# Attention sweep: edge-row loads and gathers split in four parts, setup memsets shared with GpSimd, and the score transpose moved into the next pipeline step on TensorE

A Trainium2 kernel in raw Bass, reviewed for correctness before it was run.

## The reference

~~~python
import numpy as np
import jax
import jax.numpy as jnp
def _softmax(x, axis=-1):
    return jax.nn.softmax(x, axis=axis)
def _gelu(x):
    return jax.nn.gelu(x, approximate=True)
def _silu(x):
    return jax.nn.silu(x)
def _sigmoid(x):
    return jax.nn.sigmoid(x)
def _layernorm(x, axis=-1, eps=1e-05):
    m = jnp.mean(x, axis=axis, keepdims=True)
    v = jnp.var(x, axis=axis, keepdims=True)
    return (x - m) / jnp.sqrt(v + eps)
def _scatter_add(tgt, idx, src, axis=0):
    return tgt.at[idx].add(src)
def _segment_sum(src, seg, n):
    return jax.ops.segment_sum(src, seg, n)
kernel_name = 'mk_gnn_preln_d2_gnn_r8_34df1c'
def setup_inputs(seed: int=0):
    np.random.seed(seed)
    _w = jnp.asarray
    def _rec_inputs():
        import jax
        import jax.numpy as jnp
        _gk = jax.random.key(seed)
        x = -0.0003713 + 1 * jax.random.normal(jax.random.fold_in(_gk, 1), (12500, 128), jnp.float32)
        src = jax.random.randint(jax.random.fold_in(_gk, 2), (200000,), 0, 12500, jnp.int32)
        dst = jnp.minimum((12500 * jax.random.uniform(jax.random.fold_in(_gk, 3), (200000,)) ** 2.0).astype(jnp.int32), 99999)
        _o = jnp.argsort(dst, stable=True)
        src = src[_o]
        dst = dst[_o]
        edge_attr_128 = 0.00013283 + 1.0001 * jax.random.normal(jax.random.fold_in(_gk, 12), (200000, 128), jnp.float32)
        edge_weight1 = jax.random.uniform(jax.random.fold_in(_gk, 14), (200000, 1), jnp.float32, 0.0, 0.999998)
        return (x, src, dst, edge_attr_128, edge_weight1)
    x, src, dst, edge_attr_128, edge_weight1 = _rec_inputs()
    def _L0_gnn_setup():
        import jax, jax.numpy as jnp
        import numpy as np
        N_NODES = 12500
        N_EDGES = 200000
        D = 128
        key = jax.random.key(seed)
        ks = jax.random.split(key, 6)
        feat = jax.random.normal(ks[0], (N_NODES, D), dtype=jnp.float32)
        src = jax.random.randint(ks[1], (N_EDGES,), 0, N_NODES, dtype=jnp.int32)
        dst = jax.random.randint(ks[2], (N_EDGES,), 0, N_NODES, dtype=jnp.int32)
        eps = jnp.zeros((1,), dtype=jnp.float32)
        scale = 1.0 / np.sqrt(D)
        W1 = jax.random.normal(ks[3], (D, D), dtype=jnp.float32) * scale
        b1 = jnp.zeros((D,), dtype=jnp.float32)
        W2 = jax.random.normal(ks[4], (D, D), dtype=jnp.float32) * scale
        b2 = jnp.zeros((D,), dtype=jnp.float32)
        return {'feat': feat, 'src': src, 'dst': dst, 'eps': eps, 'W1': W1, 'b1': b1, 'W2': W2, 'b2': b2}
    _L0_gnn_all = _L0_gnn_setup()
    _L0_gnn_in = {k: v for k, v in _L0_gnn_all.items() if k in ('eps', 'W1', 'b1', 'W2', 'b2')}
    del _L0_gnn_all
    def _L1_gnn_setup():
        import jax, jax.numpy as jnp
        import numpy as np
        N_NODES = 12500
        N_EDGES = 75000
        D = 128
        DE = 128
        EPS_LN = 1e-05
        EPS_SM = 1e-16
        key = jax.random.key(seed)
        ks = jax.random.split(key, 12)
        x = jax.random.normal(ks[0], (N_NODES, D), jnp.float32)
        edge_index = jax.random.randint(ks[1], (2, N_EDGES), 0, N_NODES, dtype=jnp.int64)
        edge_type = jax.random.uniform(ks[2], (N_EDGES, 1), jnp.float32)
        edge_vector = jax.random.normal(ks[3], (N_EDGES, DE), jnp.float32)
        s_t = 1.0 / np.sqrt(D + DE)
        s = 1.0 / np.sqrt(D)
        Wt = jax.random.normal(ks[4], (D + DE, D), jnp.float32) * s_t
        bt = jnp.zeros((D,), jnp.float32)
        Wq = jax.random.normal(ks[5], (D, D), jnp.float32) * s
        bq = jnp.zeros((D,), jnp.float32)
        Wk = jax.random.normal(ks[6], (D, D), jnp.float32) * s
        bk = jnp.zeros((D,), jnp.float32)
        Wv = jax.random.normal(ks[7], (D, D), jnp.float32) * s
        bv = jnp.zeros((D,), jnp.float32)
        gamma = jnp.ones((D,), jnp.float32)
        beta = jnp.zeros((D,), jnp.float32)
        return {'x': x, 'edge_index': edge_index, 'edge_type': edge_type, 'edge_vector': edge_vector, 'gamma': gamma, 'beta': beta, 'Wt': Wt, 'bt': bt, 'Wq': Wq, 'bq': bq, 'Wk': Wk, 'bk': bk, 'Wv': Wv, 'bv': bv}
    _L1_gnn_all = _L1_gnn_setup()
    _L1_gnn_in = {k: v for k, v in _L1_gnn_all.items() if k in ('gamma', 'beta', 'Wt', 'bt', 'Wq', 'bq', 'Wk', 'bk', 'Wv', 'bv')}
    del _L1_gnn_all
    return {'x': x, 'src': src, 'dst': dst, 'edge_attr_128': edge_attr_128, 'edge_weight1': edge_weight1, 'L0_gnn_eps': _L0_gnn_in['eps'], 'L0_gnn_W1': _L0_gnn_in['W1'], 'L0_gnn_b1': _L0_gnn_in['b1'], 'L0_gnn_W2': _L0_gnn_in['W2'], 'L0_gnn_b2': _L0_gnn_in['b2'], 'L1_gnn_gamma': _L1_gnn_in['gamma'], 'L1_gnn_beta': _L1_gnn_in['beta'], 'L1_gnn_Wt': _L1_gnn_in['Wt'], 'L1_gnn_bt': _L1_gnn_in['bt'], 'L1_gnn_Wq': _L1_gnn_in['Wq'], 'L1_gnn_bq': _L1_gnn_in['bq'], 'L1_gnn_Wk': _L1_gnn_in['Wk'], 'L1_gnn_bk': _L1_gnn_in['bk'], 'L1_gnn_Wv': _L1_gnn_in['Wv'], 'L1_gnn_bv': _L1_gnn_in['bv']}
def reference(x, src, dst, edge_attr_128, edge_weight1, L0_gnn_eps, L0_gnn_W1, L0_gnn_b1, L0_gnn_W2, L0_gnn_b2, L1_gnn_gamma, L1_gnn_beta, L1_gnn_Wt, L1_gnn_bt, L1_gnn_Wq, L1_gnn_bq, L1_gnn_Wk, L1_gnn_bk, L1_gnn_Wv, L1_gnn_bv):
    import jax
    import jax.numpy as jnp
    def _L0_gnn_ref(feat, src, dst, eps, W1, b1, W2, b2):
        import jax, jax.numpy as jnp
        import numpy as np
        N_NODES = 12500
        N_EDGES = 200000
        D = 128
        msgs = feat[src]
        neigh = jax.ops.segment_sum(msgs, dst, num_segments=N_NODES)
        rst = (1.0 + eps[0]) * feat + neigh
        h = jax.nn.relu(rst @ W1 + b1)
        h = h @ W2 + b2
        return jax.nn.relu(h)
    def _L1_gnn_ref(x, edge_index, edge_type, edge_vector, gamma, beta, Wt, bt, Wq, bq, Wk, bk, Wv, bv):
        import jax, jax.numpy as jnp
        import numpy as np
        N_NODES = 12500
        N_EDGES = 75000
        D = 128
        DE = 128
        EPS_LN = 1e-05
        EPS_SM = 1e-16
        d_sqrt = jnp.sqrt(jnp.asarray(D, x.dtype))
        residual = x
        mu = jnp.mean(x, axis=-1, keepdims=True)
        var = jnp.var(x, axis=-1, keepdims=True)
        h = (x - mu) / jnp.sqrt(var + EPS_LN) * gamma + beta
        src, dst = (edge_index[0], edge_index[1])
        x_j = h[src]
        x_i = h[dst]
        t = jax.nn.gelu(jnp.concatenate([x_j, edge_vector], axis=1) @ Wt + bt, approximate=False)
        q = x_i @ Wq + bq
        k = t @ Wk + bk
        attn = jnp.sum(k * q, axis=-1, keepdims=True)
        attn = attn * edge_type / d_sqrt
        m = jax.ops.segment_max(attn, dst, num_segments=N_NODES)
        e = jnp.exp(attn - m[dst])
        s = jax.ops.segment_sum(e, dst, num_segments=N_NODES)
        a = e / (s[dst] + EPS_SM)
        msg = a * (t @ Wv + bv)
        aggr = jax.ops.segment_sum(msg, dst, num_segments=N_NODES)
        return residual + jax.nn.gelu(aggr, approximate=False)
    edge_index = jnp.stack([src, dst])
    h = jnp.maximum(_layernorm(x, axis=-1), 0.0)
    x = x + _L0_gnn_ref(h, src, dst, L0_gnn_eps, L0_gnn_W1, L0_gnn_b1, L0_gnn_W2, L0_gnn_b2)
    h = jnp.maximum(_layernorm(x, axis=-1), 0.0)
    x = x + _L1_gnn_ref(h, edge_index, edge_weight1, edge_attr_128, L1_gnn_gamma, L1_gnn_beta, L1_gnn_Wt, L1_gnn_bt, L1_gnn_Wq, L1_gnn_bq, L1_gnn_Wk, L1_gnn_bk, L1_gnn_Wv, L1_gnn_bv)
    return x
_drawn_inputs = setup_inputs
def setup_inputs(seed=0):
    import zlib
    import numpy as np
    out = dict(_drawn_inputs(seed))
    spreads = {'L0_gnn_b1': (0.0, 0.8),
     'L0_gnn_b2': (0.0, 0.609),
     'L1_gnn_gamma': (1.0, 0.6),
     'L1_gnn_beta': (0.0, 0.8),
     'L1_gnn_bt': (0.0, 0.8),
     'L1_gnn_bq': (0.0, 0.8),
     'L1_gnn_bk': (0.0, 2.0),
     'L1_gnn_bv': (0.0, 0.8)}
    factors = {'edge_attr_128': 4.338, 'edge_weight1': 8.0, 'L1_gnn_Wq': 8.0, 'L1_gnn_Wk': 8.0}
    for name, (base, spread) in spreads.items():
        noise = np.random.default_rng([zlib.crc32(name.encode()), seed]).standard_normal(out[name].shape)
        drawn = base * np.exp(spread * noise) if base else spread * noise
        out[name] = jnp.asarray(drawn.astype(out[name].dtype))
    for name, factor in factors.items():
        out[name] = (out[name] * factor).astype(out[name].dtype)
    return out
~~~

## The kernel before

This version passed the check below.

Parts that the change does not touch are left out, as marked.

~~~python
from contextlib import ExitStack
import numpy as np
import concourse.bass as bass
from concourse import mybir
from concourse.alu_op_type import AluOpType as ALU
F32 = mybir.dt.float32
I32 = mybir.dt.int32
BF16 = mybir.dt.bfloat16
ACT = mybir.ActivationFunctionType
AX = mybir.AxisListType
P = 128
D = 128
N = 12500
E = 200000
WIN = 40
SUB = 2
BLOCK = P * SUB
BPC = 8
CHUNK = BPC * BLOCK
COLS = BPC * SUB
NCH = -(-E // CHUNK)
NBLK = NCH * BPC
QUADS = COLS // 4
CW = BPC * WIN
SPAN = 264
BIG = 1e30
FAR = 1e38
TILES = -(-(N + WIN) // P)
NP = TILES * P
WIDE = 96
QSPAN = SPAN - WIN + WIDE
NW = -(-(N + QSPAN) // P) * P
GT = 7
GROUPS = TILES // GT
GN = GT * P
HALF = GN // 2
PB = 112
KB = NBLK // PB
LN_EPS = 1e-5
SM_EPS = 1e-16
PEEL = 4
TAIL = E - (NCH - 1) * CHUNK
TAIL_BLOCKS = TAIL // BLOCK
TAIL_PARTS = (TAIL - TAIL_BLOCKS * BLOCK) // SUB
assert TILES % (2 * GT) == 0 and NBLK % PB == 0 and NCH % 4 == 2 and TAIL % SUB == 0 and HALF <= 512
def wait(eng, sem, value):
    if isinstance(value, int) and value <= 0:
        return
    eng.wait_ge(sem, value)
class Chunk:
    def __init__(self, base, n):
# ... lines 52 to 79 left out
def build_gnn(nc, a):
    with ExitStack() as ctx:
        def sb(name, shape, dt=F32):
            return ctx.enter_context(nc.sbuf_tensor(name, shape, dt))
        h0 = nc.dram_tensor("h0_rows", [NP, D], F32, kind="Internal").ap()
        res = nc.dram_tensor("residual_rows", [NP, D], F32, kind="Internal").ap()
        arow = nc.dram_tensor("source_rows", [NP, D], F32, kind="Internal").ap()
        qk = nc.dram_tensor("qk_cols", [D, NW], F32, kind="Internal").ap()
        ck = nc.dram_tensor("qk_bias_cols", [1, NW], F32, kind="Internal").ap()
        fades = nc.dram_tensor("fades", [2, SPAN], F32, kind="Internal").ap()
        ew = nc.dram_tensor("edge_products", [NCH, P, COLS * D], F32, kind="Internal").ap()
        first = nc.dram_tensor("first_starts", [1, NBLK + NCH], F32, kind="Internal").ap()
# ... lines 92 to 109 left out
        span = nc.values_load(g["span"][0:1, 0:1], min_val=0, max_val=N)
        gin_sweeps(nc, a, g, h0, ew, first, span)
        node_mid(nc, a, g, res, arow, qk, ck)
        with nc.sbuf_tensor("rows", [33, NW], F32) as rows:
            g["rows"] = rows
            attention_sweeps(nc, a, g, arow, ew, qk, ck, fades, first, span)
            node_end(nc, a, g, res)
class Stage:
    def __init__(self, nc, ctx, name):
        self.nc, self.ctx, self.name, self.sems = nc, ctx, name, []
    def sb(self, name, shape, dt=F32):
        return self.ctx.enter_context(self.nc.sbuf_tensor(f"{self.name}_{name}", shape, dt))
    def two(self, name, shape, dt=F32):
        return [self.sb(f"{name}{j}", shape, dt) for j in range(2)]
    def ps(self, name, shape=(P, 512)):
        return self.ctx.enter_context(self.nc.psum_tensor(f"{self.name}_{name}", list(shape), F32))
    def sem(self, name):
        s = self.ctx.enter_context(self.nc.semaphore(f"{self.name}_{name}"))
        self.sems.append(s)
        return s
    def sem2(self, name):
        return [self.sem(f"{name}_{j}") for j in range(2)]
    def clear(self):
        self.nc.all_engine_barrier()
# ... lines 134 to 136 left out
def constants(nc, a, g):
    with ExitStack() as ctx:
        st = Stage(nc, ctx, "constants")
        iota_i = st.sb("iota_i", [P, WIN], I32)
        zeroed, identity_ready, iota_ready = st.sem("zeroed"), st.sem("identity_ready"), st.sem("iota_ready")
        eps_in, ones_ready, float_ready = st.sem("eps_in"), st.sem("ones_ready"), st.sem("float_ready")
        block = ctx.enter_context(nc.Block())
        @block.sync
        def _(sp):
            sp.dma_start(g["eps1"][:, :], a["eps"].to_broadcast([P, 1])).then_inc(eps_in, 16)
        @block.gpsimd
        def _(gp):
            gp.memset(g["ident"][:, :], 0.0).then_inc(zeroed, 1)
            gp.iota(iota_i[:, :], pattern=[[1, WIN]], base=0, channel_multiplier=0).then_inc(iota_ready, 1)
            gp.wait_ge(zeroed, 1)
            gp.affine_select(out=g["ident"][:, :], in_=g["ident"][:, :], compare_op=ALU.not_equal, fill=1.0,
                             base=0, pattern=[[-1, P]], channel_multiplier=1).then_inc(identity_ready, 1)
            gp.wait_ge(identity_ready, 1)
        @block.vector
        def _(v):
# ... lines 157 to 163 left out
NORM_STEPS = ("stats", "held", "means", "var", "std", "rstd", "shift")
def norm_steps(st, name):
    return {**{k: st.sem(f"{name}_{k}") for k in NORM_STEPS}, "spare": st.sb(name + "_spare", [1, 1])}
def norm_moments(v, x, m, s, G):
    for t in range(GT):
        v.bn_stats(m["stats"][:, t, :], x[:, t, :]).then_inc(s["stats"], 1)
    wait(v, s["stats"], (G + 1) * GT)
    wait(v, s["held"], G)
    v.tensor_tensor(s["spare"][:, :], m["eps"][0:1, 0:1], m["eps"][0:1, 0:1], ALU.mult).then_inc(s["held"], 1)
    for t in range(GT):
        v.bn_aggr(m["mv"][:, t, :], m["stats"][:, t, :]).then_inc(s["means"], 1)
# ... lines 175 to 189 left out
def node_norm(nc, a, g, h0):
    with ExitStack() as ctx:
# ... lines 192 to 196 left out
        s = norm_steps(st, "n")
        h_ready, hT_ready, acc_ready = st.sem("h_ready"), st.sem("hT_ready"), st.sem("acc_ready")
        x_rows = a["x"].rearrange("(g t p) d -> g p t d", t=GT, p=P)
        h_rows = h0.rearrange("(g t p) d -> g p t d", t=GT, p=P)
# ... lines 201 to 265 left out
def edge_tables(nc, a, g, first):
    with ExitStack() as ctx:
# ... lines 268 to 274 left out
        low_ps, high_ps = st.ps("low_ps", (P, 1024)), st.ps("high_ps", (P, 1024))
        dst_in, blocks_in = st.sem("dst_in"), st.sem("blocks_in")
        low_ready, high_ready, low_turned = st.sem("low_ready"), st.sem("high_ready"), st.sem("low_turned")
        high_turned, copied, chunks_ready = st.sem("high_turned"), st.sem("copied"), st.sem("chunks_ready")
        latest_ready, start_ready, tables_ready = st.sem("latest_ready"), st.sem("start_ready"), st.sem("tables_ready")
        start_out = st.sem("start_out")
        by_chunk = lambda x: x.rearrange("p (c b) -> p c b", b=BPC)
        st.clear()
# ... lines 283 to 291 left out
        def _(v):
# ... lines 293 to 298 left out
            v.wait_ge(high_turned, 1)
            for half in range(2):
                at, n = 4 * PB * half, min(KB - 4 * half, 4) * PB
                v.tensor_copy(low_row[0:1, at:at + n], low_ps[0:1, 512 * half:512 * half + n]).then_inc(copied, 1)
                v.tensor_copy(high_row[0:1, at:at + n], high_ps[0:1, 512 * half:512 * half + n]).then_inc(copied, 1)
            v.wait_ge(copied, 4)
            v.tensor_reduce(chunk_low[:, :], by_chunk(low_row[:, :]), AX.X, ALU.min).then_inc(chunks_ready, 1)
# ... lines 306 to 326 left out
def first_windows(nc, g, first, name):
    with nc.semaphore(name) as copied, nc.Block() as block:
# ... lines 329 to 332 left out
def next_windows(nc, g, st, s):
    bank = s["bank"]
    half = NBLK // 2
    with nc.Block() as block:
        @block.vector
        def _(v):
# ... lines 339 to 347 left out
            for k in range(2):
                v.tensor_tensor(g["rel"][:, k * half:(k + 1) * half, :], g["dst"][:, k * half:(k + 1) * half, :],
                                bank[k][:, 0:half].unsqueeze(2).to_broadcast([P, half, SUB]),
                                ALU.subtract).then_inc(s["tables"], 1)
            v.wait_ge(s["tables"], 5)
        @block.tensor
        def _(pe):
            pe.wait_ge(s["capped"], 1)
            for k in range(2):
                pe.matmul(bank[k][:, 0:half], g["ones"][0:1, :], g["capped"][0:1, k * half:(k + 1) * half],
                          start=True, stop=True).then_inc(s["spread"], 1)
def onehot_op(v, g, out, c, op=ALU.is_equal):
# ... lines 360 to 370 left out
def inside(eng, reg):
    return eng.snap(reg, min_val=0, max_val=SPAN - WIN)
def hold(gp, g, held, c):
    wait(gp, held, c)
    gp.tensor_tensor(g["spare"][0:1, 0:1], g["ones"][0:1, 0:1], g["ones"][0:1, 0:1], ALU.mult).then_inc(held, 1)
def gather_chunk(gp, idx, rows, out, done, op=ALU.bypass, cols=range(COLS)):
    for k in cols:
        gp.indirect_dma_start(out=out[:, k, :], out_offset=None, in_=rows[:, :], compute_op=op,
                              in_offset=bass.IndirectOffsetOnAxis(ap=idx[:, k:k + 1], axis=0)).then_inc(done, 16)
def gin_sweeps(nc, a, g, h0, ew, first, span):
    with ExitStack() as ctx:
        st = Stage(nc, ctx, "gin")
# ... lines 383 to 405 left out
        with nc.Fori(0, span + 1, WIN):
            st.clear()
            next_windows(nc, g, st, w)
            with nc.Block() as block:
                @block.sync
                def _(sp):
                    def step(f, bk):
                        if not f:
                            return
                        c, h, j = f.c, f.h, f.j
                        wait(sp, gathered[j], 16 * COLS * h)
                        sp.dma_start(idx[j][:, :], src[bass.ds(c, 1)].rearrange("a p k -> p (a k)")).then_inc(idx_in[j], 16)
                        wait(sp, turned, QUADS * (c - 1))
# ... lines 419 to 429 left out
                    over_chunks(sp, step)
                @block.gpsimd
                def _(gp):
                    def step(f, bk):
                        if f:
                            wait(gp, idx_in[f.j], 16 * (f.h + 1))
                            wait(gp, sums_ready, f.c - 1)
                            hold(gp, g, held, f.c)
                            gather_chunk(gp, idx[f.j], h0, hs[f.j], gathered[f.j])
                    over_chunks(gp, step)
                @block.tensor
                def _(pe):
# ... lines 442 to 455 left out
                    def add_rows(bk):
                        c, h, j = bk.c, bk.h, bk.j
                        wait(pe, gathered[j], 16 * COLS * (h + 1))
                        wait(pe, hot_ready, c + 1)
                        wait(pe, added, (c - 1) * BPC)
                        for b in range(BPC):
                            for k in range(b * SUB, (b + 1) * SUB):
# ... lines 463 to 476 left out
                def _(act):
                    def step(f, bk):
# ... lines 479 to 493 left out
                        wait(act, ew_sb, QUADS * (f.c + 1))
                        act.dma_start(ew[bass.ds(f.c, 1)].rearrange("a p n -> p (a n)"),
                                      ews[f.j][:, :, :].rearrange("p k d -> p (k d)")).then_inc(ew_out[f.j], 16)
                    over_chunks(act, step)
# ... lines 498 to 500 left out
                def _(v):
                    def step(f, bk):
# ... lines 503 to 505 left out
                        if bk:
                            load_bases(v, dve_regs, g, bk.c)
                            for b in range(BPC):
                                at = window(v, dve_regs[b])
                                if b == 0:
                                    wait(v, sums_ready, bk.c + 1)
                                wait(v, added, bk.c * BPC + b)
                                v.tensor_tensor(g["acc"][:, bass.ds(at, WIN)], g["acc"][:, bass.ds(at, WIN)],
                                                sums[bk.j][:, b * WIN:(b + 1) * WIN], ALU.add).then_inc(added, 1)
                    over_chunks(v, step)
                    v.wait_ge(added, NCH * BPC)
def node_mid(nc, a, g, res, arow, qk, ck):
    with ExitStack() as ctx:
        st = Stage(nc, ctx, "node_mid")
        W = {k: st.sb("w_" + k, [P, D]) for k in ("W1", "W2", "Wt", "Wq", "WkT", "b2", "bt")}
# ... lines 521 to 525 left out
        pb = [st.ps(f"pb{u}", (P, 1024)) for u in range(2)]
        weights_in = st.sem("weights_in")
        x_in, r_out, a_out, q_out = st.sem2("x_in"), st.sem2("r_out"), st.sem2("a_out"), st.sem2("q_out")
        s1 = norm_steps(st, "s1")
        s2 = norm_steps(st, "s2")
        names = ("u_ps", "u_sb", "y_ps", "y_sb", "x1", "h2", "r", "hn", "t_ps", "hT", "a_ps", "a_sb",
                 "q_ps", "q_sb", "k_ps", "c_ps", "k_sb", "c_sb")
        s = {k: st.sem("m_" + k) for k in names}
        st.clear()
        block = ctx.enter_context(nc.Block())
# ... lines 536 to 539 left out
        flat = lambda t: t[:, :, :].rearrange("p t d -> p (t d)")
        one = lambda rows, G: rows[bass.ds(G, 1)].rearrange("a p t d -> p (a t) d")
        def pairs(eng, steps, behind):
            def both(f, i):
# ... lines 544 to 588 left out
        def _(pe):
            pe.wait_ge(weights_in, 16 * n_weights)
            def halves(out, u, lhsT, rhs, sem):
                for h in range(2):
                    mm = pe.matmul(out[0:lhsT.shape[1], 512 * h:512 * h + HALF], lhsT, rhs(h), start=True, stop=True)
                mm.then_inc(sem, 1)
            def by_tile(out, lhs, rhs, sem):
                for t in range(GT):
                    mm = pe.matmul(out[:, t * P:(t + 1) * P], lhs[:, t, :], rhs[:, :], start=True, stop=True)
                mm.then_inc(sem, 1)
            def first(G, i, u):
                wait(pe, s["c_sb"], G - 3)
# ... lines 601 to 697 left out
def attention_sweeps(nc, a, g, arow, ew, qk, ck, fades, first, span):
    with ExitStack() as ctx:
        st = Stage(nc, ctx, "attention")
        acc, rows = g["acc"], g["rows"]
        wgt = st.sb("wgt", [P, NBLK * SUB])
        idx = st.two("idx", [P, COLS], I32)
        t = [st.sb(f"t{k}", [P, COLS, D]) for k in range(4)]
        tT = st.two("tT", [P, 512])
        qw, cw = st.two("qw", [P, QSPAN]), st.two("cw", [P, SPAN])
        zeros = st.sb("zeros", [1, QSPAN], BF16)
        miss, attn = st.sb("miss", [P, COLS, WIN]), st.sb("attn", [P, COLS])
        biased, below = st.sb("biased", [P, COLS, WIN]), st.sb("below", [P, COLS, WIN])
        masked = st.two("masked", [P, COLS, WIN])
        xm = st.sb("xm", [P, CW])
        bm = st.sb("bm", [2 * WIN, BPC // 2])
        mnew, mdiff = st.sb("mnew", [1, SPAN]), st.sb("mdiff", [1, SPAN])
        fade_row, fade = st.two("fade_row", [1, SPAN]), st.two("fade", [P, SPAN])
        e_hot = st.two("e_hot", [P, COLS, WIDE])
        tT_ps = [st.ps(f"tT_ps{k}") for k in range(2)]
        sc_ps = st.ps("sc_q", (P, 1024))
        xm_bank, row_bank = st.ps("xm_bank"), st.ps("row_bank")
        sum_ps, tot_ps = st.ps("sum_ps"), st.ps("tot_ps")
        w = {"bank": [xm_bank, row_bank],
             "capped": st.sem("w_capped"), "tables": st.sem("w_tables"), "spread": st.sem("w_spread")}
        setup, held = st.sem("setup"), st.sem("held")
        idx_in, qw_in, fade_in, fade_out = (st.sem2(x) for x in ("idx_in", "qw_in", "fade_in", "fade_out"))
        gathered = [st.sem(f"gathered_{k}") for k in range(4)]
        ew_in = [[st.sem(f"ew_in_{k}_{r}") for r in range(2)] for k in range(4)]
        names = ("t_sb", "tT_ps", "tT_sb", "sc_q", "miss", "biased", "prod", "score", "attn", "masked", "xm", "xm_ps",
                 "bm", "bm_ps", "mold", "raised", "mnew_ps", "mdiff", "kept", "fade", "below", "e_hot",
                 "t_used", "sums_ps", "faded", "added", "sfaded", "sadded")
        s = {k: st.sem("a_" + k) for k in names}
        src = a["src_chunks"]
        sp_reg, last_reg, mid_reg = (e.alloc_register(x) for e, x in (
            (nc.sync, "att_sp"), (nc.vector, "att_last"), (nc.vector, "att_mid")))
        block_regs = [nc.vector.alloc_register(f"att_block{b}") for b in range(BPC)]
        pe_regs = [[nc.tensor.alloc_register(f"att_pe{k}_{b}") for b in range(BPC)] for k in range(4)]
        half = COLS // 2
        with nc.Block() as block:
            @block.sync
            def _(sp):
                sp.dma_start(wgt[:, :], a["wgt_cols"]).then_inc(setup, 16)
                sp.wait_ge(s["added"], 1)
                sp.dma_start(qk[:, NP:NW], acc[:, 0:NW - NP]).then_inc(setup, 16)
                sp.dma_start(ck[:, NP:NW], acc[0:1, 0:NW - NP]).then_inc(setup, 16)
                sp.wait_ge(setup, 48)
            @block.vector
            def _(v):
                v.memset(acc[:, :], 0.0).then_inc(s["added"], 1)
                v.memset(rows[0:1, :], -BIG).then_inc(s["added"], 1)
                v.memset(rows[32:33, :], 0.0).then_inc(s["added"], 1)
                v.memset(zeros[:, :], 0.0).then_inc(s["added"], 1)
                for j in range(2):
                    v.memset(e_hot[j][:, :, :], 0.0).then_inc(s["added"], 1)
                v.wait_ge(s["added"], 6)
        first_windows(nc, g, first, "copied_att")
        with nc.Fori(0, span + 1, WIN):
            st.clear()
            next_windows(nc, g, st, w)
            with nc.Block() as block:
                @block.sync
                def _(sp):
                    def loads(f):
                        c, h, j = f.c, f.h, f.j
                        load_span(sp, sp_reg, g, c)
                        k, uses = f.two_before
                        wait(sp, gathered[k], 16 * COLS * uses)
                        sp.dma_start(idx[j][:, :], src[bass.ds(c, 1)].rearrange("a p k -> p (a k)")).then_inc(idx_in[j], 16)
                        for r in range(2):
                            wait(sp, s["t_used"], 2 * (c - 4) + r + 1)
                            sp.dma_start(t[f.k][:, r * half:(r + 1) * half, :].rearrange("p k d -> p (k d)"),
                                         ew[bass.ds(c, 1), :, r * half * D:(r + 1) * half * D].rearrange(
                                             "a p n -> p (a n)")).then_inc(ew_in[f.k][r], 16)
                        wait(sp, s["sc_q"], QUADS * (c - 1))
                        at = window(sp, sp_reg)
                        sp.dma_start(qw[j][:, :], qk[:, bass.ds(at, QSPAN)]).then_inc(qw_in[j], 16)
                        wait(sp, s["biased"], BPC * (c - 1))
                        at = window(sp, sp_reg)
                        sp.dma_start(cw[j][:, :], ck[:, bass.ds(at, SPAN)].to_broadcast([P, SPAN])).then_inc(qw_in[j], 16)
                    def spread_fade(bk):
                        c, h, j = bk.c, bk.h, bk.j
                        wait(sp, fade_out[j], 16 * (h + 1))
                        sp.dma_start(fade[j][:, :], fades[j:j + 1, :].to_broadcast([P, SPAN])).then_inc(fade_in[j], 16)
                    def step(f, mid, late, last):
                        if f:
                            loads(f)
                        if last:
                            spread_fade(last)
                    over_stages(sp, step)
                @block.gpsimd
                def _(gp):
                    def step(f, bk):
                        if f:
                            wait(gp, idx_in[f.j], 16 * (f.h + 1))
                            for r in range(2):
                                wait(gp, ew_in[f.k][r], 16 * (f.g + 1))
                                hold(gp, g, held, 2 * f.c + r)
                                gather_chunk(gp, idx[f.j], arow, t[f.k], gathered[f.k], ALU.add,
                                             range(r * half, (r + 1) * half))
                    over_chunks(gp, step)
                @block.tensor
                def _(pe):
                    def turn_gelu(f, q):
                        c, h, j = f.c, f.h, f.j
                        wait(pe, s["t_sb"], QUADS * c + q + 1)
                        wait(pe, s["tT_sb"], QUADS * c + q - 1)
                        for k in range(4):
                            mm = pe.transpose(tT_ps[q % 2][:, k * P:(k + 1) * P], t[f.k][:, 4 * q + k, :], g["ident"][:, :])
                        mm.then_inc(s["tT_ps"], 1)
                    def scores(f, q):
                        c, h, j = f.c, f.h, f.j
                        if q == 0:
                            wait(pe, qw_in[j], 32 * (h + 1))
                            wait(pe, s["biased"], BPC * c)
                        wait(pe, s["tT_sb"], QUADS * c + q + 1)
                        for n in range(4 * q, 4 * q + 4):
                            if n % SUB == 0:
                                off = inside(pe, pe_regs[f.k][n // SUB])
                            o = 512 * (n // half) + (n % half) * WIN
                            mm = pe.matmul(sc_ps[:, o:o + WIDE], tT[q % 2][:, (n % 4) * P:(n % 4 + 1) * P],
                                           qw[j][:, bass.ds(off, WIDE)], start=True, stop=True)
                        mm.then_inc(s["sc_q"], 1)
                    def turn_scores(bk):
                        c = bk.c
                        wait(pe, s["xm"], c + 1)
# ... lines 823 to 829 left out
                        wait(pe, s["bm"], c + 1)
                        wait(pe, s["below"], BPC * c)
                        for k in range(BPC // 2):
                            mm = pe.matmul(row_bank[0:1, k * 2 * WIN:(k + 1) * 2 * WIN], bm[:, k:k + 1],
                                           g["ident"][0:2 * WIN, 0:2 * WIN], start=True, stop=True)
                        mm.then_inc(s["bm_ps"], 1)
                    def spread_running(bk):
                        wait(pe, s["raised"], BPC * (bk.c + 1))
                        pe.matmul(row_bank[:, 0:SPAN], g["ones"][0:1, :], mnew[:, :], start=True, stop=True).then_inc(s["mnew_ps"], 1)
                    def sums(bk):
                        c, h, j = bk.c, bk.h, bk.j
                        wait(pe, s["e_hot"], c + 1)
                        wait(pe, s["added"], c)
                        wait(pe, s["sadded"], c)
                        pe.matmul(sum_ps[:, 0:QSPAN], zeros[0:1, 0:P], zeros[:, :], start=True, stop=True, skip_group_check=True)
                        pe.matmul(tot_ps[0:33, 0:SPAN], zeros[0:1, 0:33], zeros[:, 0:SPAN], start=True, stop=True, skip_group_check=True)
                        for b in range(BPC):
                            off = inside(pe, pe_regs[bk.k][b])
                            for k in range(b * SUB, (b + 1) * SUB):
                                mm = pe.matmul(sum_ps[:, bass.ds(off, WIDE)], t[bk.k][:, k, :], e_hot[j][:, k, :],
                                               start=False, stop=True, skip_group_check=True)
                            if (b + 1) % (BPC // 2) == 0:
                                mm.then_inc(s["t_used"], 1)
                        for b in range(BPC):
                            off = inside(pe, pe_regs[bk.k][b])
                            for k in range(b * SUB, (b + 1) * SUB):
                                mm = pe.matmul(tot_ps[0:33, bass.ds(off, WIN)], g["ones"][:, 0:33], e_hot[j][:, k, 0:WIN],
                                               start=False, stop=True, skip_group_check=True)
                        mm.then_inc(s["sums_ps"], 1)
                    def step(f, mid, late, last):
                        if f:
                            load_offsets(pe, pe_regs[f.k], g, f.c)
                            turn_gelu(f, 0)
                            turn_gelu(f, 1)
                            scores(f, 0)
                        if mid:
                            spread_maxima(mid)
                        if f:
                            turn_gelu(f, 2)
                            scores(f, 1)
                            turn_gelu(f, 3)
                            scores(f, 2)
                            scores(f, 3)
                        if mid:
                            spread_running(mid)
                        if late:
                            sums(late)
                        if f:
                            turn_scores(f)
                    over_stages(pe, step)
                @block.scalar
                def _(act):
                    def gelu(f, q):
                        if q == 0:
                            wait(act, gathered[f.k], 16 * COLS * (f.g + 1))
                        x = t[f.k][:, 4 * q:4 * q + 4, :]
                        act.activation(x, x, ACT.Gelu).then_inc(s["t_sb"], 1)
                    def copy_tT(f, q):
                        wait(act, s["tT_ps"], QUADS * f.c + q + 1)
                        wait(act, s["sc_q"], QUADS * f.c + q - 1)
                        act.activation(tT[q % 2][:, :], tT_ps[q % 2][:, :], ACT.Copy).then_inc(s["tT_sb"], 1)
                    def exps(bk):
                        c, h, j = bk.c, bk.h, bk.j
                        wait(act, s["mdiff"], c + 1)
                        wait(act, fade_out[j], 16 * h)
                        act.activation(fade_row[j][:, :], mdiff[:, :], ACT.Exp).then_inc(s["fade"], 1)
                        wait(act, s["below"], BPC * (c + 1))
                        wait(act, s["sums_ps"], c - 1)
                        act.activation(e_hot[j][:, :, 0:WIN], below[:, :, :], ACT.Exp).then_inc(s["e_hot"], 1)
                        wait(act, s["fade"], c + 1)
                        wait(act, fade_in[j], 16 * h)
                        wait(act, s["sadded"], c - 1)
                        act.dma_start(fades[j:j + 1, :], fade_row[j][:, :]).then_inc(fade_out[j], 16)
                    def step(f, mid, late, last):
                        if f:
                            gelu(f, 0)
# ... lines 906 to 911 left out
                            copy_tT(f, 3)
                        if mid:
                            exps(mid)
                    over_stages(act, step)
                @block.vector
                def _(v):
# ... lines 918 to 922 left out
                    def score(f):
                        c, h, j = f.c, f.h, f.j
                        load_offsets(v, block_regs, g, c)
                        for b in range(BPC):
# ... lines 927 to 930 left out
                            if b % (BPC // 2) == 0:
                                wait(v, s["sc_q"], QUADS * c + (QUADS // 2 if b == 0 else QUADS))
                            cols, o = slice(b * SUB, (b + 1) * SUB), 512 * (b * SUB // half) + b * SUB % half * WIN
                            v.tensor_tensor(biased[:, cols, :], sc_ps[:, o:o + SUB * WIN].rearrange("p (s n) -> p s n", s=SUB),
                                            cw[j][:, bass.ds(off, WIN)].unsqueeze(1).to_broadcast([P, SUB, WIN]),
# ... lines 936 to 942 left out
                        wait(v, s["score"], c + 1)
                        v.tensor_tensor(attn[:, :], attn[:, :], wgt[:, bass.ds(c * COLS, COLS)],
                                        ALU.mult).then_inc(s["attn"], 1)
                        wait(v, s["attn"], c + 1)
                        wait(v, s["below"], BPC * (c - 1))
                        v.scalar_tensor_tensor(masked[j][:, :, :], miss[:, :, :], -FAR,
                                               attn[:, :].unsqueeze(2).to_broadcast([P, COLS, WIN]),
                                               ALU.mult, ALU.add).then_inc(s["masked"], 1)
                        wait(v, s["masked"], c + 1)
# ... lines 952 to 954 left out
                    def add_sums(last):
                        c, h, j = last.c, last.h, last.j
                        load_span(v, last_reg, g, c)
                        at = window(v, last_reg)
                        nodes, total = acc[:, bass.ds(at, SPAN)], rows[32:33, bass.ds(at, SPAN)]
                        wait(v, fade_in[j], 16 * (h + 1))
                        wait(v, s["added"], c)
                        v.tensor_tensor(nodes, nodes, fade[j][:, :], ALU.mult).then_inc(s["faded"], 1)
                        wait(v, s["sadded"], c)
                        v.tensor_tensor(total, total, fade[j][32:33, :], ALU.mult).then_inc(s["sfaded"], 1)
                        wait(v, s["sums_ps"], c + 1)
                        wait(v, s["faded"], c + 1)
                        v.tensor_tensor(nodes, nodes, sum_ps[:, 0:SPAN], ALU.add).then_inc(s["added"], 1)
                        wait(v, s["sfaded"], c + 1)
                        v.tensor_tensor(total, total, tot_ps[32:33, 0:SPAN], ALU.add).then_inc(s["sadded"], 1)
                    def block_maxima(bk):
                        c = bk.c
# ... lines 972 to 975 left out
                    def raise_maxima(bk):
                        c = bk.c
                        load_span(v, mid_reg, g, c)
                        top = rows[0:1, bass.ds(window(v, mid_reg), SPAN)]
                        load_offsets(v, block_regs, g, c)
                        wait(v, s["kept"], c)
# ... lines 982 to 993 left out
                        wait(v, s["mdiff"], c + 1)
                        v.tensor_tensor(top, top, mnew[:, :], ALU.max).then_inc(s["kept"], 1)
                    def below_maxima(bk):
                        c, h, j = bk.c, bk.h, bk.j
                        for b in range(BPC):
                            off = inside(v, block_regs[b])
                            if b == 0:
                                wait(v, s["mnew_ps"], c + 1)
                                wait(v, s["e_hot"], c)
                            cols = slice(b * SUB, (b + 1) * SUB)
                            v.tensor_tensor(below[:, cols, :], masked[j][:, cols, :],
                                            row_bank[:, bass.ds(off, WIN)].unsqueeze(1).to_broadcast([P, SUB, WIN]),
                                            ALU.subtract).then_inc(s["below"], 1)
                    def step(f, mid, late, last):
                        if last:
                            add_sums(last)
                        if f:
                            misses(f)
                        if mid:
                            block_maxima(mid)
                            raise_maxima(mid)
                        if mid:
                            below_maxima(mid)
                        if f:
                            score(f)
                    over_stages(v, step)
                    v.wait_ge(s["added"], NCH)
                    v.wait_ge(s["sadded"], NCH)
                    v.wait_ge(s["kept"], NCH)
def node_end(nc, a, g, res):
    with ExitStack() as ctx:
        st = Stage(nc, ctx, "node_end")
        wv, bv = st.sb("wv", [P, D]), st.sb("bv_rows", [P, D])
        tc, gl, rr, oo = (st.two("e_" + k, [P, GT, D]) for k in ("tc", "gl", "rr", "oo"))
        sr = st.two("e_s", [1, GN])
        num = st.two("e_num", [P, GT, D])
        total, den, rden = st.two("e_total", [P, GT]), st.two("e_den", [P, GT]), st.two("e_rden", [P, GT])
        pv = [st.ps(f"pv{u}", (P, 1024)) for u in range(2)]
        pd = [st.ps(f"pd{u}") for u in range(2)]
        names = ("tc", "sr", "pv", "total", "den", "rden", "num", "gl", "oo")
        s = {k: st.sem("e_" + k) for k in names}
        weights_in, r_in, o_out = st.sem("ew_in"), st.sem2("er_in"), st.sem2("eo_out")
        r_rows = res.rearrange("(g t p) d -> g p t d", t=GT, p=P)
        o_rows = a["out"].rearrange("(g t p) d -> g p t d", t=GT, p=P)
        one = lambda rows, G: rows[bass.ds(G, 1)].rearrange("a p t d -> p (a t) d")
        st.clear()
        block = ctx.enter_context(nc.Block())
# ... lines 1041 to 1062 left out
        def _(act):
            def take(G, i, u):
                wait(act, s["pv"], G - 1)
                act.activation(tc[u][:, :, :].rearrange("p t d -> p (t d)"), g["acc"][:, bass.ds(G * GN, GN)],
                               ACT.Copy).then_inc(s["tc"], 1)
                act.activation(sr[u][0:1, :], g["rows"][32:33, bass.ds(G * GN, GN)], ACT.Copy).then_inc(s["sr"], 1)
            def gelu(G, i, u):
                wait(act, s["num"], (G + 1) * GT)
# ... lines 1071 to 1113 left out
def kernel(x, src, dst, edge_attr_128, edge_weight1, L0_gnn_eps, L0_gnn_W1, L0_gnn_b1, L0_gnn_W2, L0_gnn_b2,
# ... lines 1115 to 1124 left out
    arrays = {
        "x": np.pad(np.asarray(x), ((0, NP - N), (0, 0))),
        "src_chunks": np.ascontiguousarray(chunked(src, 0).reshape(NCH, P, COLS)),
        "dst_cols": cols(chunked(dst, N)),
        "dst_blocks": dst_pad.reshape(NBLK, BLOCK),
# ... lines 1130 to 1139 left out
    a = {k: nc.dram_tensor("in_" + k, list(v.shape), mybir.dt.from_np(v.dtype), kind="ExternalInput").ap()
         for k, v in arrays.items()}
    a["out"] = nc.dram_tensor("out_rows", [NP, D], F32, kind="ExternalOutput").ap()
# ... lines 1143 to 1146 left out
~~~

## The change

The attention sweep should overlap better. Each chunk's edge rows are loaded, gathered onto and released in four parts of four columns instead of two halves, so a buffer starts refilling sooner. TensorE no longer ends a chunk by waiting for VectorE's block maxima. It transposes those maxima in the next step, after the first transpose of the new chunk. Some of the one-time zeroing moves from VectorE to GpSimd so that the two run side by side.

~~~diff
--- before.py
+++ after.py
@@ -26,8 +26,9 @@
 BIG = 1e30
 FAR = 1e38
 TILES = -(-(N + WIN) // P)
 NP = TILES * P
+PARTS = 4
 WIDE = 96
 QSPAN = SPAN - WIN + WIDE
 NW = -(-(N + QSPAN) // P) * P
 GT = 7
@@ -721,9 +722,9 @@
              "capped": st.sem("w_capped"), "tables": st.sem("w_tables"), "spread": st.sem("w_spread")}
         setup, held = st.sem("setup"), st.sem("held")
         idx_in, qw_in, fade_in, fade_out = (st.sem2(x) for x in ("idx_in", "qw_in", "fade_in", "fade_out"))
         gathered = [st.sem(f"gathered_{k}") for k in range(4)]
-        ew_in = [[st.sem(f"ew_in_{k}_{r}") for r in range(2)] for k in range(4)]
+        ew_in = [[st.sem(f"ew_in_{k}_{r}") for r in range(PARTS)] for k in range(4)]
         names = ("t_sb", "tT_ps", "tT_sb", "sc_q", "miss", "biased", "prod", "score", "attn", "masked", "xm", "xm_ps",
                  "bm", "bm_ps", "mold", "raised", "mnew_ps", "mdiff", "kept", "fade", "below", "e_hot",
                  "t_used", "sums_ps", "faded", "added", "sfaded", "sadded")
         s = {k: st.sem("a_" + k) for k in names}
@@ -731,8 +732,9 @@
         sp_reg, last_reg, mid_reg = (e.alloc_register(x) for e, x in (
             (nc.sync, "att_sp"), (nc.vector, "att_last"), (nc.vector, "att_mid")))
         block_regs = [nc.vector.alloc_register(f"att_block{b}") for b in range(BPC)]
         pe_regs = [[nc.tensor.alloc_register(f"att_pe{k}_{b}") for b in range(BPC)] for k in range(4)]
+        pc = COLS // PARTS
         half = COLS // 2
         with nc.Block() as block:
             @block.sync
             def _(sp):
@@ -744,13 +746,17 @@
             @block.vector
             def _(v):
                 v.memset(acc[:, :], 0.0).then_inc(s["added"], 1)
                 v.memset(rows[0:1, :], -BIG).then_inc(s["added"], 1)
-                v.memset(rows[32:33, :], 0.0).then_inc(s["added"], 1)
                 v.memset(zeros[:, :], 0.0).then_inc(s["added"], 1)
+                v.wait_ge(s["added"], 3)
+            @block.gpsimd
+            def _(gp):
+                gp.memset(rows[32:33, :], 0.0).then_inc(s["sadded"], 1)
                 for j in range(2):
-                    v.memset(e_hot[j][:, :, :], 0.0).then_inc(s["added"], 1)
-                v.wait_ge(s["added"], 6)
+                    gp.wait_ge(s["sadded"], j + 1)
+                    gp.memset(e_hot[j][:, :, :], 0.0).then_inc(s["sadded"], 1)
+                gp.wait_ge(s["sadded"], 3)
         first_windows(nc, g, first, "copied_att")
         with nc.Fori(0, span + 1, WIN):
             st.clear()
             next_windows(nc, g, st, w)
@@ -762,12 +768,12 @@
                         load_span(sp, sp_reg, g, c)
                         k, uses = f.two_before
                         wait(sp, gathered[k], 16 * COLS * uses)
                         sp.dma_start(idx[j][:, :], src[bass.ds(c, 1)].rearrange("a p k -> p (a k)")).then_inc(idx_in[j], 16)
-                        for r in range(2):
-                            wait(sp, s["t_used"], 2 * (c - 4) + r + 1)
-                            sp.dma_start(t[f.k][:, r * half:(r + 1) * half, :].rearrange("p k d -> p (k d)"),
-                                         ew[bass.ds(c, 1), :, r * half * D:(r + 1) * half * D].rearrange(
+                        for r in range(PARTS):
+                            wait(sp, s["t_used"], PARTS * (c - 4) + r + 1)
+                            sp.dma_start(t[f.k][:, r * pc:(r + 1) * pc, :].rearrange("p k d -> p (k d)"),
+                                         ew[bass.ds(c, 1), :, r * pc * D:(r + 1) * pc * D].rearrange(
                                              "a p n -> p (a n)")).then_inc(ew_in[f.k][r], 16)
                         wait(sp, s["sc_q"], QUADS * (c - 1))
                         at = window(sp, sp_reg)
                         sp.dma_start(qw[j][:, :], qk[:, bass.ds(at, QSPAN)]).then_inc(qw_in[j], 16)
@@ -788,13 +794,13 @@
                 def _(gp):
                     def step(f, bk):
                         if f:
                             wait(gp, idx_in[f.j], 16 * (f.h + 1))
-                            for r in range(2):
+                            for r in range(PARTS):
                                 wait(gp, ew_in[f.k][r], 16 * (f.g + 1))
-                                hold(gp, g, held, 2 * f.c + r)
+                                hold(gp, g, held, PARTS * f.c + r)
                                 gather_chunk(gp, idx[f.j], arow, t[f.k], gathered[f.k], ALU.add,
-                                             range(r * half, (r + 1) * half))
+                                             range(r * pc, (r + 1) * pc))
                     over_chunks(gp, step)
                 @block.tensor
                 def _(pe):
                     def turn_gelu(f, q):
@@ -847,9 +853,9 @@
                             off = inside(pe, pe_regs[bk.k][b])
                             for k in range(b * SUB, (b + 1) * SUB):
                                 mm = pe.matmul(sum_ps[:, bass.ds(off, WIDE)], t[bk.k][:, k, :], e_hot[j][:, k, :],
                                                start=False, stop=True, skip_group_check=True)
-                            if (b + 1) % (BPC // 2) == 0:
+                            if (b + 1) % (BPC // PARTS) == 0:
                                 mm.then_inc(s["t_used"], 1)
                         for b in range(BPC):
                             off = inside(pe, pe_regs[bk.k][b])
                             for k in range(b * SUB, (b + 1) * SUB):
@@ -859,8 +865,11 @@
                     def step(f, mid, late, last):
                         if f:
                             load_offsets(pe, pe_regs[f.k], g, f.c)
                             turn_gelu(f, 0)
+                        if mid:
+                            turn_scores(mid)
+                        if f:
                             turn_gelu(f, 1)
                             scores(f, 0)
                         if mid:
                             spread_maxima(mid)
@@ -873,10 +882,8 @@
                         if mid:
                             spread_running(mid)
                         if late:
                             sums(late)
-                        if f:
-                            turn_scores(f)
                     over_stages(pe, step)
                 @block.scalar
                 def _(act):
                     def gelu(f, q):
@@ -1011,9 +1018,8 @@
                             misses(f)
                         if mid:
                             block_maxima(mid)
                             raise_maxima(mid)
-                        if mid:
                             below_maxima(mid)
                         if f:
                             score(f)
                     over_stages(v, step)
~~~

## The check

The check is the build for the chip, then a run in the instruction-level simulator with its race detector on. The run must end, and the outputs must be finite and agree with the reference within bounds. The ways it can end:

A. it passes
B. a data race: two accesses to the same memory (SBUF, PSUM or DRAM) that nothing orders, a PSUM bank conflict among them
C. a semaphore race: a wait that different increments can meet, or an increment or clear that is not ordered with a wait and can change what the wait sees
D. deadlock or hang: instructions wait on each other for ever, whether the build finds the cycle, the simulator stops, or the run times out
E. NaN or inf turns up in an output or on the way
F. wrong values: finite, but they differ from the reference by more than the check allows
G. a read of memory that was never written or still holds another tile's data, or an access out of bounds
H. the build refuses the kernel: no space, an operand or instruction that the hardware rules do not allow, or a check of the builder such as low-precision accumulation
I. the chip stops the program with an error

## The review, before the run

**Part counts.** `COLS` is 16, so `pc` is 4 and `BPC // PARTS` is 2. In `sums`, `(b + 1) % 2 == 0` increments `t_used` after b = 1, 3, 5, 7, which is after columns 3, 7, 11, 15. That makes four increments per chunk.
- SP waits for `PARTS * (c - 4) + r + 1`. Part r of chunk c therefore waits until part r of chunk c-4 has been read by its last matmul. The gelu and the transposes of c-4 come earlier still.
- For c < 4 the value is at most 0 and `wait` skips it.
- The source slice `r * pc * D:(r + 1) * pc * D` matches `t[f.k][:, r * pc:(r + 1) * pc, :]`.

**`ew_in`.** There is one semaphore per (k, r) and one DMA per use. The wait is `16 * (f.g + 1)`, and no two loads in flight share a semaphore. The stage now holds about 61 semaphores by count, below the 256 on the core, of which some are reserved.

**`held`.** Each `hold` adds one. Before hold (c, r) exactly `4c + r` increments have been issued, which equals `PARTS * f.c + r`.

**`gathered`.** It still receives 16 DMAs per chunk. ACT and SP wait for `16 * COLS` multiples, which remain right. The gather-adds touch only columns whose load was waited for.

**Setup block.**
- VectorE makes three increments of `added` and waits for 3. SP's wait for 1 is met by `acc`, the first memset, as before.
- GpSimd makes three increments of `sadded`, with waits at 1, 2 and 3.
- `rows[32:33]` and `rows[0:1]` are disjoint partitions. All of `e_hot` is still zeroed, and ACT later rewrites only `0:WIN`.
- Leaving the block orders the engines. The existing code already needs this: SP, with no body in `next_windows`, loads window starts in the following block.
- `st.clear()` then resets `sadded` before VectorE increments it.

**`turn_scores(mid)`, least trusted.** The pipeline must run f = c, mid = c-1, late = c-2, last = c-3. `add_sums` opens VectorE's step, and its sums must come from an earlier TensorE step.

Deadlock:
- TensorE in step c runs `turn_gelu(c,0)` and then waits for `xm` >= c. That comes from `score(c-1)` in VectorE step c-1.
- That step needs `xm_ps` and `bm_ps` of c-2, `mnew_ps` of c-2 and `sc_q` of c-1. TensorE issues all of them in step c-1, before this wait.
- `turn_gelu(c,0)` needs ACT's gelu of c. It follows `exps(c-2)`, which needs `below` of c-2 and `add_sums(c-4)`, both in VectorE step c-1 before `score(c-1)`.
- The loads of c need `sums(c-4)`, from TensorE step c-2.
- Nothing in that chain waits for `turn_scores(c-1)`, so there is no cycle.
- VectorE step c then gets `xm_ps`, and `spread_maxima(c-1)` follows on TensorE.

Reuse of buffers and banks:
- `xm` is a single buffer. `score(c)` overwrites it only after `block_maxima(c-1)`, which must wait for `xm_ps` because it consumes `xm_bank`.
- `xm_bank` is rewritten after `wait(pe, s["xm"], c + 1)`. `score(c)` follows the previous bank read on VectorE. This relation is unchanged.
- `turn_gelu(c,0)` now runs before the `xm` wait, but it touches only `tT_ps[0]` and `t[f.k]`, guarded by `tT_sb` and `t_sb`.
- `scores(c,0)` keeps its own `biased` wait for `sc_ps`.
- `row_bank`, `sum_ps` and `tot_ps` keep their waits.

Ends of the pipeline: the first step has no mid. In the drain step f is absent, and `turn_scores(mid)` still precedes `spread_maxima(mid)`. Every chunk is transposed once.

**Other points.** The VectorE edit merges two adjacent `if mid:` bodies and keeps their order. No SBUF or PSUM allocation is added, and `half` is still defined for the score layout. Arithmetic is unchanged.

**What is left.** The bodies of `over_stages`, `turn_scores` and `block_maxima` are partly hidden. `sadded` is also used before the first clear, but so are `setup` and `added` in the version that passed.

Chances: A 87%, B 4%, C 3%, D 3%, E 0.5%, F 1%, G 0.5%, H 1%, I 0%.

Forecast: A

## The result

The version passed the check.

## Which parts matter

Each of these was run through the same check:

- the change without its part at lines 748 to 769 (from `v.memset(rows[32:33, :], 0.0).then_inc(s["added"], 1)`) of the kernel before: deadlocked ("DeadlockException: Deadlock detected! / simulate(): machine quiescent with 27 timeline(s) still parked — deadlock: /   core 0 I-12007: parked on SemWait { wait: SyncWait { sync_type: semaphore, id: 230, ant_name: Some("attention_a_sc_q"), wait_mode: sem_ge_imm, wait_value: Some(2), wait_reg: None }, receive_overhead_ns: 11 }")

## Why

**What the left-out run decides.** Lines 748 to 769 of the kernel before span two edits: the setup memsets and SP's load loop, up to the `ew[...]` source slice. Putting both back to the old form leaves SP with `for r in range(2)`, while GpSimd still runs `for r in range(PARTS)` and `sums` still increments `t_used` four times a chunk.

Count chunk 0 of the first sweep.
- SP loads two halves and signals `ew_in[f.k][0]` and `ew_in[f.k][1]`.
- GpSimd passes r = 0 and r = 1 and gathers columns 0 to 7. It then waits at r = 2 on `ew_in[f.k][2]`, which no instruction increments.
- `gathered` therefore stops at 8 * 16 = 128. ACT's first `gelu` waits for `16 * COLS` = 256, so `t_sb` stays at 0.
- TensorE's `turn_gelu(f, 0)` waits for `t_sb` >= 1 and never reaches `scores`.
- VectorE's `score` waits for `QUADS // 2` = 2 on `sc_q`. That agrees with the parked wait on `attention_a_sc_q` with value 2. ACT's `copy_tT` for q = 3 would also wait for 2, but it comes after the `gelu` that is already stuck.

So the load loop is required by the other four-part edits. The old setup block was self-consistent and had passed, so nothing suggests it played a part. Reverting the setup alone was not run.

**Why the four-part pipeline holds.** `COLS // PARTS` is 4 columns and `BPC // PARTS` is 2 blocks, which is the same 4 columns. The t-th increment of a chunk follows the last `sum_ps` matmul on part t. SP's `wait(sp, s["t_used"], PARTS * (c - 4) + r + 1)` therefore releases exactly the part whose readers are done. Keeping the factor 2 there with four increments per chunk would release buffers too early from chunk 5 on (not run). `hold` adds one per call, and `PARTS * f.c + r` is the number of earlier calls.

**Why the setup holds.** SP still waits `s["added"]` >= 1 for the `acc` memset before it copies zeros to `qk` and `ck`. GpSimd counts on `sadded`, so that wait can be met only by VectorE's first memset. Had GpSimd incremented `added`, its memset could have met SP's wait (not run). VectorE's total fell from 6 to 3 with its own increments. `st.clear()`, which opens with an all-engine barrier, stands between this use of `sadded` and the sweep's `wait(v, s["sadded"], c)`.

**Why the moved transpose holds.** In TensorE's step, `turn_scores(mid)` comes before `spread_maxima(mid)`. VectorE's matching step runs `block_maxima(mid)` before `score(f)`, so the next `xm` is written only after the old maxima have been taken, provided `block_maxima` waits for `xm_ps` in its left-out lines. Placed after `spread_maxima(mid)`, TensorE would wait on `bm`, which VectorE derives from a transpose that TensorE had yet to issue (not run; the bodies that join them are partly left out). Guarded by `mid`, the last chunk is still transposed in the drain step.

**Not settled.** No run leaves out only the transpose move, only the setup, or only the VectorE merge. The merge changes no order.

## On a chip

The pass says nothing of speed: the edge loads fall from 512 KiB to 256 KiB per DMA, and the Trainium skill's page "SBUF — State Buffer" gives every DMA transfer a roughly fixed cost of about 2 µs. The skill's page "DMA: Bandwidth & Descriptors" warns that an accumulating DMA can lose a write landing beside it on the same bytes; here the code's wait on `ew_in` before each gather-add is what keeps a part's load and the adds onto it apart. No chip run is shown.

## The review in hindsight

The forecast was right. The step that carried it was counting the parts: `t_used` increments after columns 3, 7, 11 and 15 against SP's `PARTS * (c - 4) + r + 1`, then one `ew_in` semaphore per (k, r). The run with the old load loop and the old setup put back shows how much rests on the part counts agreeing, since two unsignalled parts are enough to stop every engine.

The review named `turn_scores(mid)` as the place of least trust. Its chain back through `score(c-1)`, `mnew_ps` of c-2 and the loads of c found no cycle, and the pass agrees, though no run isolates that move.

One small gap: the `ew_in` paragraph checked the wait value and the number of DMAs in flight, but did not state that SP and GpSimd must run the same number of parts. That equality is the one the deadlock turned on. It was plain in the two `range(PARTS)` loops.

## What to carry to other kernels

When a transfer is split into more parts, list every place that holds the part count: the producer's loop, the consumer's loop, the slice bounds, the semaphore array, the release increments and each wait's multiplier. All must change together; here a producer left at two parts against a consumer at four deadlocked the whole pipeline. The tool may name a wait far downstream, as `sc_q` did, so walk back from it to the first wait that nothing increments.
